# A change to a kernel

A Trainium2 kernel in raw Bass. Each change is traced through the code before it is run; then its result is given, and at the end why.

## The inputs

From the reference program:

~~~python
kernel_name = 'mk_rec_standalone_d1_rec_r8_165e10'
~~~

The reference program's inputs, by name, type and shape:

~~~text
r_dense_x: float32 [2048, 13]
r_sparse_off: int32 [26, 2048]
L0_rec_sparse_idx: int32 [26, 2048]
L0_rec_emb_tables: float32 [26, 12500, 64]
L0_rec_W_bot0: float32 [13, 512]
L0_rec_b_bot0: float32 [512]
L0_rec_W_bot1: float32 [512, 256]
L0_rec_b_bot1: float32 [256]
L0_rec_W_bot2: float32 [256, 64]
L0_rec_b_bot2: float32 [64]
L0_rec_W_top0: float32 [415, 512]
L0_rec_b_top0: float32 [512]
L0_rec_W_top1: float32 [512, 256]
L0_rec_b_top1: float32 [256]
L0_rec_W_top2: float32 [256, 1]
L0_rec_b_top2: float32 [1]
~~~

## The kernel

This version passes the check below.

~~~python
from contextlib import ExitStack
import concourse.bass as bass
from concourse import mybir
F32 = mybir.dt.float32
BF16 = mybir.dt.bfloat16
F16 = mybir.dt.float16
I32 = mybir.dt.int32
ALU = mybir.AluOpType
ACT = mybir.ActivationFunctionType
AX = mybir.AxisListType
P = 128
T = 26
FEA = T + 1
ROWS = 12500
D = 64
B = 2048
NB = B // P
HALF = B // 2
STEPS = 2 * NB - 1
DENSE, H0, H1 = 13, 512, 256
Y0, Y1 = 512, 256
CH = 256
NCH = B // CH
HCH = CH // 2
QUAD = 4
NJ = (T + QUAD - 1) // QUAD
FPAD = 32
SUB = 4
UNITS = HCH // (SUB * QUAD)
GB = 2 * SUB * QUAD
BANK = 512
BEATS = 8
ROWS_LEFT = NB + NB // 2 - 1
LAG = NB - 2
def build(nc, off, idx, tables, xT, Wb0, bb0, Wb1, bb1, Wb2, bb2, Wt0, bt0, Wt1, bt1, Wt2, bt2, out):
    with ExitStack() as ctx:
        def sb(name, shape, dt=F32):
            return ctx.enter_context(nc.sbuf_tensor(name, shape, dt))
        def sem(name):
            return ctx.enter_context(nc.semaphore(name))
        featT = sb("featT", [P, FEA * HALF])
        wt0 = sb("wt0", [P, NJ, Y0])
        z = sb("z", [P, 2, NJ, 2, HCH])
        x_sb = sb("x_sb", [DENSE, B])
        staged = sb("staged", [P, 2, GB, FPAD])
        NR = NB * D
        loop = sb("loop", [P, 2 * NR + 16 * P + NR])
        ge_lo = sb("ge_lo", [P, NB, P], BF16)
        eq_hi = sb("eq_hi", [P, NB, NB], BF16)
        lt_hi = sb("lt_hi", [P, NB, NB], BF16)
        lo_all = sb("lo_all", [P, (T + 1) * NB], F16)
        hi_all = sb("hi_all", [P, (T + 1) * NB], F16)
        lo_slot = sb("lo_slot", [P, NB])
        idx_all = sb("idx_all", [P, (T + 2) * NB], I32)
        idx_slot = sb("idx_slot", [P, 2, NB], I32)
        seg = sb("seg", [P, 2, NB])
        k_row = sb("k_row", [1, T * 32], I32)
        ident = sb("ident", [P, P])
        iota_l = sb("iota_l", [P, P], BF16)
        ones = sb("ones", [P, P], BF16)
        zeros = sb("zeros", [P, P], BF16)
        iota_h = sb("iota_h", [P, NB])
        bag_base = sb("bag_base", [P, NB])
        wt2 = sb("wt2", [P, Y1 // P])
        bias = sb("bias", [P, 16])
        cb0, cb1, cb2, ct0, ct1, ct2 = 0, 4, 6, 7, 11, 13
        def parts(tile, *widths):
            at, found = 0, []
            for w in widths:
                found.append(tile[:, at:at + w])
                at += w
            return found
        rows, member, pooled = parts(loop, 2 * NR, 16 * P, NR)
        rows = rows.rearrange("p (a r) -> p a r", a=2)
        member = member.rearrange("p (s b) -> p s b", b=P)
        top0, top1, wt1, y_out = parts(loop, Y0 // P * CH, Y1 // P * CH, Y0 // P * Y1, 2 * CH)
        top0 = top0.rearrange("p (m c) -> p m c", c=CH)
        top1 = top1.rearrange("p (m c) -> p m c", c=CH)
        wt1 = wt1.rearrange("p (k n) -> p k n", n=Y1)
        early = z[:, :, :, :, :].rearrange("p s n h b -> p (s n h b)")
        wb0, wb1, wb2, hid0, hid1 = parts(early, H0, H0 // P * H1, H1 // P * D, H0 // P * CH, H1 // P * CH)
        wb1 = wb1.rearrange("p (k n) -> p k n", n=H1)
        wb2 = wb2.rearrange("p (k n) -> p k n", n=D)
        hid0 = hid0.rearrange("p (m c) -> p m c", c=CH)
        hid1 = hid1.rearrange("p (m c) -> p m c", c=CH)
        wb0 = wb0[0:DENSE, :]
        late = featT[:, (FEA - 8) * HALF:]
        TN = T * NB
        PW = STEPS + LAG
        (thr_raw, thr_i, lo_i, hi_i, idx_raw, idx_base, passed, block_end, k_of_step, k_int, off0, thr) = parts(
            late, B, TN, TN, TN, TN, TN, (NB - 1) * PW, NB, 32, 32, 1, B + 1)
        thr_raw, thr_i, lo_i, hi_i, idx_raw, idx_base, k_int = (
            x.bitcast(I32) for x in (thr_raw, thr_i, lo_i, hi_i, idx_raw, idx_base, k_int))
        thr_raw, passed, k_of_step, k_int, off0, thr = (x[0:T, :] for x in (thr_raw, passed, k_of_step, k_int, off0, thr))
        ps = ctx.enter_context(nc.psum_tensor("ps", [P, 8 * BANK], F32))
        def bank(n, k=1):
            return ps[:, n * BANK:(n + k) * BANK]
        COUNTS = bank(3)[:, 0:NB]
        ACC = (0, 4)
        off_in, idx_in, w_in, x_in = sem("off_in"), sem("idx_in"), sem("w_in"), sem("x_in")
        top_in = sem("top_in")
        consts_ready = sem("consts_ready")
        pool_step = sem("pool_step")
        dve_step = sem("dve_step")
        idx_ready = sem("idx_ready")
        thr_ready = sem("thr_ready")
        thr_turned = sem("thr_turned")
        digit_ready = sem("digit_ready")
        hot_ready = sem("hot_ready")
        counts_ready = sem("counts_ready")
        seg_ready = sem("seg_ready")
        kint_ready = sem("kint_ready")
        krow_in = sem("krow_in")
        slot_ready = sem("slot_ready")
        rows_in = [[sem(f"rows_in_{par}{h}") for h in "ab"] for par in ("even_", "odd_")]
        member_ready = sem("member_ready")
        member_used = sem("member_used")
        acc_read = sem("acc_read")
        turned = sem("turned")
        turned_read = sem("turned_read")
        mlp_made = sem("mlp_made")
        mlp_read = sem("mlp_read")
        pads_ready = sem("pads_ready")
        staged_ready = sem("staged_ready")
        gram_made = sem("gram_made")
        gram_act = sem("gram_act")
        gram_dve = sem("gram_dve")
        x_placed = sem("x_placed")
        top_made = sem("top_made")
        top_read = sem("top_read")
        out_done = [sem("out_done_a"), sem("out_done_b")]
        pool_held, dve_held, pe_held = sem("pool_held"), sem("dve_held"), sem("pe_held")
        block = ctx.enter_context(nc.Block())
        def stair_registers(engine_type, t):
            _, ks = nc.values_load_multi_w_load_instructions(
                k_row[0:1, bass.ds(t * 32, STEPS)], engines=(engine_type,), min_val=0, max_val=NB - 1,
                skip_runtime_bounds_check_because="k is a count of at most 15 blocks")
            return [nc.s_assert_within(k, max(0, s - NB + 1), min(NB - 1, s),
                                       skip_runtime_bounds_check_because="the staircase stays within the blocks")
                    for s, k in enumerate(ks)]
        def beat_steps(u):
            return range(4 * u, min(4 * u + 4, STEPS))
        def copy_unit(eng, copy, cs, done, unit):
            eng.wait_ge(gram_made, unit + 5)
            slot, par, col = (unit // UNITS) % 2, unit % 2, unit % UNITS * SUB * QUAD
            for c in cs:
                for m in range(QUAD):
                    n = len(range(1 + m, FEA, QUAD))
                    first = c * T + m
                    src = ps[32 * c:32 * c + 32, (4 + 2 * par) * BANK:(6 + 2 * par) * BANK].rearrange(
                        "p (h g j) -> p h g j", h=2, g=SUB)[:, :, :, first:first + (n - 1) * QUAD + 1:QUAD]
                    dst = z[32 * m:32 * m + 32, slot, 0:n, :, col + c:col + SUB * QUAD:QUAD]
                    last = copy(dst.rearrange("p n h g -> p h g n"), src)
            last.then_inc(done, 1)
        def stage_batch(batch):
            nc.vector.wait_ge(gram_made, 2 * batch + 2)
            by_bag = featT[:, :].rearrange("p (f b) -> p f b", f=FEA)
            nc.vector.tensor_copy(staged[:, batch % 2, :, 0:FEA],
                                  by_bag[:, :, batch * GB:(batch + 1) * GB].rearrange("p f b -> p b f")
                                  ).then_inc(staged_ready, 1)
        def gram_unit(unit):
            pe = nc.tensor
            if unit % 2 == 0:
                pe.wait_ge(staged_ready, unit // 2 + 1)
            pe.wait_ge(gram_act, unit + 1)
            pe.wait_ge(gram_dve, unit + 1)
            for g in range(SUB):
                for half in range(2):
                    b0 = SUB * QUAD * (unit % 2) + QUAD * g
                    four = staged[D * half:D * half + D, unit // 2 % 2, b0:b0 + QUAD, :]
                    at = (4 + 2 * (unit % 2) + half) * BANK + g * P
                    last = pe.matmul(ps[:, at:at + QUAD * T], four.rearrange("p b f -> p (b f)"),
                                     four[:, :, 1:FEA], start=True, stop=True)
            last.then_inc(gram_made, 1)
        MLP_TILES = (0, 1, 2, 3), (4, 5, 6)
        @block.sync
        def _(sp):
            sp.dma_start(idx_raw, idx).then_inc(idx_in, 16)
            sp.dma_start(thr_raw, off).then_inc(off_in, 16)
            sp.dma_start(x_sb[:, :], xT).then_inc(x_in, 16)
            sp.dma_start(wb0, Wb0).then_inc(x_in, 16)
            sp.dma_start(wb1, Wb1.rearrange("(k p) n -> p k n", p=P)).then_inc(x_in, 16)
            sp.dma_start(wb2, Wb2.rearrange("(k p) n -> p k n", p=P)).then_inc(x_in, 16)
            for col, vec, n, w in ((cb0, bb0, H0, P), (cb1, bb1, H1, P), (cb2, bb2, D, D),
                                   (ct0, bt0, Y0, P), (ct1, bt1, Y1, P), (ct2, bt2, 1, 1)):
                sp.dma_start(bias[0:w, col:col + n // w], vec).then_inc(w_in, 16)
            sp.dma_start(wt2[:, :], Wt2).then_inc(w_in, 16)
            sp.dma_start(wt0[:, :, :], Wt0).then_inc(w_in, 16)
            sp.wait_ge(kint_ready, 1)
            sp.dma_start(k_row[0:1, :].rearrange("a (t s) -> a t s", t=T), k_int).then_inc(krow_in, 16)
            sp.wait_ge(turned_read, T + 2)
            sp.dma_start(wt1, Wt1.rearrange("(k p) n -> p k n", p=P)).then_inc(top_in, 16)
            answer = out.rearrange("a (h c b) -> a c h b", h=2, c=NCH)
            for c in range(NCH):
                sp.wait_ge(top_read, 7 * (c + 1))
                sp.dma_start(answer[:, c], y_out[0:1, (c % 2) * CH:(c % 2 + 1) * CH].rearrange(
                    "a (h b) -> a h b", h=2)).then_inc(out_done[c % 2], 16)
            sp.wait_ge(out_done[0], 16 * NCH // 2)
            sp.wait_ge(out_done[1], 16 * NCH // 2)
        W_IN = 8 * 16
        @block.gpsimd
        def _(pool):
            g = nc.gpsimd
            small = dict(channel_multiplier=0, allow_small_or_imprecise_dtypes=True)
            g.iota(idx_base, [[ROWS, T], [0, NB]], base=0, channel_multiplier=0).then_inc(consts_ready, 1)
            g.memset(ident[:, :], 0.0).then_inc(pool_step, 1)
            pool.wait_ge(pool_step, 1)
            g.affine_select(out=ident[:, :], in_=ident[:, :], compare_op=ALU.not_equal, fill=1.0, base=0,
                            pattern=[[-1, P]], channel_multiplier=1).then_inc(consts_ready, 1)
            g.iota(block_end, [[P, NB]], base=P, **small).then_inc(consts_ready, 1)
            g.iota(iota_l[:, :], [[1, P]], base=0, **small).then_inc(consts_ready, 1)
            g.iota(iota_h[:, :], [[1, NB]], base=0, **small).then_inc(consts_ready, 1)
            g.iota(bag_base[:, :], [[P, NB]], base=0, **small).then_inc(consts_ready, 1)
            g.memset(ones[:, :], 1.0).then_inc(consts_ready, 1)
            g.memset(zeros[:, :], 0.0).then_inc(consts_ready, 1)
            g.memset(staged[:, :, :, :], 0.0).then_inc(pads_ready, 1)
            table_rows = tables.rearrange("t r d -> (t r) d")
            with pool.Fori(0, T // 2) as it:
                for par in range(2):
                    for h in range(2):
                        pool.wait_ge(slot_ready, 4 * it + 2 * par + h + 1)
                        pool.sem_inc(pool_held, 1)
                        for k in range(h * NB // 2, (h + 1) * NB // 2):
                            g.indirect_dma_start(
                                rows[:, par, k * D:(k + 1) * D], None, table_rows,
                                bass.IndirectOffsetOnAxis(ap=idx_slot[:, par, k:k + 1], axis=0),
                            ).then_inc(rows_in[par][h], 16)
        CONSTS = 8
        @block.vector
        def _(dve):
            v = nc.vector
            chain = [0]
            def link(ins):
                chain[0] += 1
                ins.then_inc(dve_step, 1)
                dve.wait_ge(dve_step, chain[0])
            dve.wait_ge(idx_in, 16)
            dve.wait_ge(consts_ready, 1)
            v.memset(idx_all[:, TN:], 0)
            v.tensor_tensor(idx_all[:, 0:TN], idx_raw, idx_base, ALU.add).then_inc(idx_ready, 1)
            v.memset(pooled, 0.0).then_inc(acc_read, 1)
            dve.wait_ge(off_in, 16)
            v.memset(lo_all[:, TN:], 0.0)
            v.memset(hi_all[:, TN:], 0.0)
            v.memset(thr[:, 0:1], 0.0)
            v.memset(thr[:, B:B + 1], float(B))
            v.tensor_copy(off0, thr_raw[:, 0:1])
            link(v.tensor_copy(thr[:, 1:B], thr_raw[:, 1:B]))
            s = B // 2
            while s:
                n = B // (2 * s)
                mid = thr[:, s:s + (n - 1) * 2 * s + 1:2 * s]
                left = thr[:, 0:(n - 1) * 2 * s + 1:2 * s]
                right = thr[:, 2 * s:2 * s + (n - 1) * 2 * s + 1:2 * s]
                link(v.tensor_tensor(mid, mid, left, ALU.max))
                link(v.tensor_tensor(mid, mid, right, ALU.min))
                s //= 2
            link(v.tensor_scalar(off0, off0, 0.0, None, ALU.max))
            v.tensor_tensor(thr[:, 0:1], off0, thr[:, 1:2], ALU.min).then_inc(thr_ready, 1)
            dve.wait_ge(consts_ready, CONSTS)
            table = passed.rearrange("p (k j) -> p k j", k=NB - 1)
            v.memset(table[:, :, 0:LAG + 1], 0.0)
            v.memset(table[:, :, LAG + NB:], 1.0)
            starts = thr[:, P:B:P].rearrange("p (k j) -> p k j", k=1).broadcast_to([T, NB - 1, NB - 1])
            ends = block_end[0:T, 0:NB - 1].rearrange("p (k j) -> p k j", j=1).broadcast_to([T, NB - 1, NB - 1])
            link(v.tensor_tensor(table[:, :, LAG + 1:LAG + NB], starts, ends, ALU.is_ge))
            diagonal = passed[:, LAG:LAG + (NB - 1) * (PW - 1)].rearrange("p (k s) -> p s k", k=NB - 1)
            v.memset(k_int, 0)
            link(v.tensor_reduce(k_of_step[:, 0:STEPS], diagonal[:, 0:STEPS, :], AX.X, ALU.add))
            v.tensor_copy(k_int[:, 0:STEPS], k_of_step[:, 0:STEPS]).then_inc(kint_ready, 1)
            dve.wait_ge(thr_turned, 1)
            link(v.tensor_copy(thr_i.rearrange("p (t c) -> p c t", t=T),
                               bank(0)[:, 0:TN].rearrange("p (c t) -> p c t", t=T)))
            link(v.tensor_scalar(lo_i, thr_i, P - 1, None, ALU.bitwise_and))
            link(v.tensor_scalar(hi_i, thr_i, 7, None, ALU.arith_shift_right))
            link(v.tensor_copy(lo_all[:, 0:TN], lo_i))
            link(v.tensor_copy(hi_all[:, 0:TN], hi_i))
            def digits(t):
                hi = hi_all[:, bass.ds(t * NB, NB)].rearrange("p (c h) -> p c h", h=1).broadcast_to([P, NB, NB])
                io = iota_h[:, :].rearrange("p (c h) -> p c h", c=1).broadcast_to([P, NB, NB])
                v.tensor_tensor(eq_hi[:, :, :], hi, io, ALU.is_equal)
                v.tensor_tensor(lt_hi[:, :, :], hi, io, ALU.is_lt)
                v.tensor_copy(lo_slot[:, :], lo_all[:, bass.ds(t * NB, NB)]).then_inc(digit_ready, 1)
                dve.wait_ge(digit_ready, t + 1)
                dve.sem_inc(dve_held, 1)
            def low_digit(c):
                return v.tensor_scalar(ge_lo[:, c, :], iota_l[:, :], lo_slot[:, c:c + 1], None, ALU.is_ge)
            def find_seg(par, t):
                dve.wait_ge(counts_ready, t + 1)
                v.tensor_scalar(seg[:, par, :], COUNTS, -1.0, None, ALU.add).then_inc(seg_ready, 1)
            digits(0)
            for c in range(NB):
                last = low_digit(c)
            last.then_inc(hot_ready, 1)
            find_seg(0, 0)
            def table_sums(par, t):
                ks = stair_registers(mybir.EngineType.DVE, t)
                dve.wait_ge(seg_ready, t + 1)
                dve.sem_inc(dve_held, 1)
                for u in range(BEATS):
                    s1 = beat_steps(u)[-1]
                    seen = STEPS * t + STEPS + (s1 - 16) + 1 if s1 >= 16 else STEPS * t + min(s1 + 16, STEPS - 1) + 1
                    dve.wait_ge(member_used, seen)
                    dve.sem_inc(dve_held, 1)
                    for s in beat_steps(u):
                        last = v.tensor_scalar(member[:, s % 16, :], iota_l[:, :], bag_base[:, bass.ds(ks[s] * -1 + s, 1)],
                                               seg[:, par, bass.ds(ks[s], 1)], ALU.add, ALU.is_equal)
                    last.then_inc(member_ready, 1)
                    if u == 0:
                        digits(t + 1)
                    for c in (2 * u, 2 * u + 1):
                        last = low_digit(c)
                    if u == BEATS - 1:
                        last.then_inc(hot_ready, 1)
                find_seg(1 - par, t + 1)
            dve.wait_ge(krow_in, 16)
            with dve.Fori(0, T // 2) as it:
                for par in range(2):
                    table_sums(par, 2 * it + par)
            dve.wait_ge(pads_ready, 1)
            dve.wait_ge(turned_read, T + 2)
            stage_batch(0)
            for unit in range(NCH * UNITS):
                if unit % 2 == 0 and unit + 2 < NCH * UNITS:
                    stage_batch(unit // 2 + 1)
                if unit % UNITS == 0 and unit >= 2 * UNITS:
                    dve.wait_ge(top_made, 7 * (unit // UNITS - 2) + 4)
                copy_unit(dve, v.tensor_copy, (3,), gram_dve, unit)
        @block.scalar
        def _(act):
            a = nc.scalar
            def hand_indices(par, t, h):
                w = NB // 2
                a.copy(idx_slot[:, par, h * w:(h + 1) * w],
                       idx_all[:, bass.ds(t * NB + h * w, w)]).then_inc(slot_ready, 1)
            def mlp_tile(c, half, i):
                act.wait_ge(mlp_made, 7 * c + 7 * NCH // 2 * half + i + 1)
                src = bank(6 + i % 2)[:, 0:CH]
                if i < 4:
                    a.activation(hid0[:, i, :], src, ACT.Relu, bias=bias[:, cb0 + i:cb0 + i + 1]).then_inc(mlp_read, 1)
                elif i < 6:
                    a.activation(hid1[:, i - 4, :], src, ACT.Relu,
                                 bias=bias[:, cb1 + i - 4:cb1 + i - 3]).then_inc(mlp_read, 1)
                else:
                    a.activation(featT[D * half:D * half + D, bass.ds(c * CH, CH)], src[0:D, :],
                                 ACT.Relu, bias=bias[0:D, cb2:cb2 + 1]).then_inc(mlp_read, 1)
            def copy_turned(par, t):
                act.wait_ge(turned, t + 1)
                a.copy(featT[:, bass.ds(t * HALF, HALF)], bank(ACC[par], 2)).then_inc(turned_read, 1)
            def table(par, t, tile=None):
                tiles = MLP_TILES[par] if tile else ()
                for i in tiles[:1]:
                    tile(i)
                copy_turned(1 - par, t)
                for i in tiles[1:3]:
                    tile(i)
                act.wait_ge(member_used, t * STEPS + STEPS + ROWS_LEFT)
                hand_indices(par, t + 2, 0)
                for i in tiles[3:]:
                    tile(i)
                act.wait_ge(member_used, t * STEPS + 2 * STEPS)
                hand_indices(par, t + 2, 1)
                a.copy(pooled.rearrange("p (j h d) -> p h j d", h=2, d=D),
                       bank(ACC[par], 2).rearrange("p (h j d) -> p h j d", h=2, d=D)).then_inc(acc_read, 1)
            act.wait_ge(idx_ready, 1)
            for par in range(2):
                for h in range(2):
                    hand_indices(par, par, h)
            act.wait_ge(w_in, W_IN)
            act.wait_ge(thr_turned, 1)
            for half in range(2):
                with act.Fori(0, NCH // 2) as c:
                    for par in range(2):
                        table(par, NCH * half + 2 * c + par, lambda i: mlp_tile(c, half, i))
            with act.Fori(NCH, T // 2) as it:
                for par in range(2):
                    table(par, 2 * it + par)
            copy_turned(1, T)
            def top_tile(c, i):
                act.wait_ge(top_made, 7 * c + i + 1)
                if i < 4:
                    a.activation(top0[:, i, :], bank(i)[:, 0:CH], ACT.Relu,
                                 bias=bias[:, ct0 + i:ct0 + i + 1]).then_inc(top_read, 1)
                elif i < 6:
                    a.activation(top1[:, i - 4, :], bank(i - 4)[:, 0:CH], ACT.Relu,
                                 bias=bias[:, ct1 + i - 4:ct1 + i - 3]).then_inc(top_read, 1)
                else:
                    if c >= 2:
                        act.wait_ge(out_done[c % 2], 16 * (c // 2))
                    a.activation(y_out[0:1, (c % 2) * CH:(c % 2 + 1) * CH], bank(2)[0:1, 0:CH], ACT.Sigmoid,
                                 bias=bias[0:1, ct2:ct2 + 1]).then_inc(top_read, 1)
            for c in range(NCH):
                if c >= 2:
                    act.wait_ge(top_made, 7 * (c - 2) + 4)
                for half in range(2):
                    last = a.copy(z[D:P, c % 2, NJ - 1, half, :],
                                  featT[D * half:D * half + D, c * HCH:(c + 1) * HCH])
                last.then_inc(x_placed, 1)
                for u in range(UNITS):
                    copy_unit(act, a.copy, (0, 1, 2), gram_act, UNITS * c + u)
                    if c and u:
                        top_tile(c - 1, u - 1)
            for i in range(7):
                top_tile(NCH - 1, i)
        @block.tensor
        def _(pe):
            mm = nc.tensor.matmul
            pe.sem_inc(member_used, STEPS)
            pe.sem_inc(turned_read, 1)
            pe.sem_inc(mlp_read, 1)
            pe.sem_inc(gram_made, 4)
            pe.sem_inc(gram_act, 2)
            pe.sem_inc(gram_dve, 2)
            pe.wait_ge(consts_ready, CONSTS)
            pe.wait_ge(thr_ready, 1)
            for c in range(NB):
                last = nc.tensor.transpose(bank(0)[:, c * T:(c + 1) * T], thr[:, c * P:(c + 1) * P], ident[0:T, 0:T])
            last.then_inc(thr_turned, 1)
            def count(t):
                pe.wait_ge(hot_ready, t + 1)
                for c in range(NB):
                    mm(COUNTS, ones[:, :], lt_hi[:, c, :], start=(c == 0), stop=False)
                for c in range(NB):
                    last = mm(COUNTS, ge_lo[:, c, :], eq_hi[:, c, :], start=False, stop=(c == NB - 1))
                last.then_inc(counts_ready, 1)
            count(0)
            def top_tile(c, i):
                zc = z[:, c % 2].rearrange("p n h b -> p n (h b)")
                if i == 0:
                    pe.wait_ge(x_placed, c + 1)
                    pe.wait_ge(gram_act, UNITS * (c + 1) + 2)
                    pe.wait_ge(gram_dve, UNITS * (c + 1) + 2)
                    if c == 0:
                        pe.wait_ge(top_in, 16)
                if i < 4:
                    if c:
                        pe.wait_ge(top_read, 7 * (c - 1) + (5, 6, 7, 4)[i])
                    dst = bank(i)[:, 0:CH]
                    pairs = [(wt0[:, n, i * P:(i + 1) * P], zc[:, n]) for n in range(NJ)]
                else:
                    pe.wait_ge(top_read, 7 * c + (4, 4, 6)[i - 4])
                    if i < 6:
                        dst = bank(i - 4)[:, 0:CH]
                        pairs = [(wt1[:, k, (i - 4) * P:(i - 3) * P], top0[:, k, :]) for k in range(Y0 // P)]
                    else:
                        dst = bank(2)[0:1, 0:CH]
                        pairs = [(wt2[:, k:k + 1], top1[:, k, :]) for k in range(Y1 // P)]
                for k, (weights, moving) in enumerate(pairs):
                    last = mm(dst, weights, moving, start=(k == 0), stop=(k == len(pairs) - 1))
                last.then_inc(top_made, 1)
            def mlp_tile(c, half, i):
                n7 = 7 * c + 7 * NCH // 2 * half
                pe.wait_ge(mlp_read, n7 + (1, 1, 2, 3, 5, 5, 7)[i])
                if i < 4:
                    pe.sem_inc(pe_held, 1)
                dst = bank(6 + i % 2)[:, 0:CH]
                if i < 4:
                    mm(dst, wb0[:, i * P:(i + 1) * P], x_sb[:, bass.ds(half * HALF + c * CH, CH)],
                       start=True, stop=True).then_inc(mlp_made, 1)
                elif i < 6:
                    for k in range(H0 // P):
                        last = mm(dst, wb1[:, k, (i - 4) * P:(i - 3) * P], hid0[:, k, :],
                                  start=(k == 0), stop=(k == H0 // P - 1))
                    last.then_inc(mlp_made, 1)
                else:
                    for k in range(H1 // P):
                        last = mm(dst[0:D, :], wb2[:, k, :], hid1[:, k, :], start=(k == 0), stop=(k == H1 // P - 1))
                    last.then_inc(mlp_made, 1)
            def turn(par, t):
                pe.wait_ge(acc_read, t + 1)
                for j in range(NB // 2):
                    last = nc.tensor.transpose(bank(ACC[par], 2)[:, j * P:(j + 1) * P],
                                               pooled[:, j * P:(j + 1) * P], ident[:, :])
                last.then_inc(turned, 1)
            def table(par, it, t, tile=None):
                ks = stair_registers(mybir.EngineType.PE, t)
                acc = ACC[par]
                pe.wait_ge(turned_read, t + 1)
                for h in range(2):
                    mm(bank(acc + h)[:, 0:D], zeros[:, :], zeros[:, 0:D], start=True, stop=False, skip_group_check=True)
                pe.wait_ge(rows_in[par][0], 128 * it + 128)
                for u in range(BEATS):
                    if u == 2:
                        turn(1 - par, t)
                        pe.wait_ge(rows_in[par][1], 128 * it + 128)
                    pe.wait_ge(member_ready, t * BEATS + u + 1)
                    for s in beat_steps(u):
                        mm(ps[:, bass.ds(ks[s] * -D + (s * D + acc * BANK), D)], member[:, s % 16, :],
                           rows[:, par, bass.ds(ks[s] * D, D)], start=False, stop=(s == STEPS - 1),
                           skip_group_check=True).then_inc(member_used, 1)
                    if tile and u % 2 == 0 and u // 2 < len(MLP_TILES[par]):
                        tile(MLP_TILES[par][u // 2])
                count(t + 1)
            pe.wait_ge(krow_in, 16)
            pe.wait_ge(x_in, 64)
            pe.wait_ge(w_in, W_IN)
            for half in range(2):
                with pe.Fori(0, NCH // 2) as c:
                    for par in range(2):
                        table(par, NCH // 2 * half + c, NCH * half + 2 * c + par, lambda i: mlp_tile(c, half, i))
            with pe.Fori(NCH, T // 2) as it:
                for par in range(2):
                    table(par, it, 2 * it + par)
            turn(1, T)
            for c in range(NCH):
                for u in range(UNITS):
                    gram_unit(UNITS * c + u)
                    if c and u:
                        top_tile(c - 1, u - 1)
            for i in range(7):
                top_tile(NCH - 1, i)
_INS = ["off", "idx", "tables", "xT", "Wb0", "bb0", "Wb1", "bb1", "Wb2", "bb2", "Wt0", "bt0", "Wt1", "bt1", "Wt2", "bt2"]
def kernel(r_dense_x, r_sparse_off, L0_rec_sparse_idx, L0_rec_emb_tables, L0_rec_W_bot0, L0_rec_b_bot0,
           L0_rec_W_bot1, L0_rec_b_bot1, L0_rec_W_bot2, L0_rec_b_bot2, L0_rec_W_top0, L0_rec_b_top0,
           L0_rec_W_top1, L0_rec_b_top1, L0_rec_W_top2, L0_rec_b_top2):
    import numpy as np
    import concourse.bacc as bacc
    from concourse.bass_utils import run_bass_kernel_spmd as run
    def column(vec, w):
        return np.ascontiguousarray(np.asarray(vec).reshape(-1, w).T)
    w0 = np.asarray(L0_rec_W_top0)
    wt0 = np.zeros((P, NJ, Y0), w0.dtype)
    row = D
    for i in range(FEA):
        for j in range(i + 1, FEA):
            wt0[32 * ((j - 1) % QUAD) + i, (j - 1) // QUAD] = w0[row]
            row += 1
    wt0[D:P, NJ - 1] = w0[0:D]
    data = {
        "off": np.asarray(r_sparse_off),
        "idx": np.ascontiguousarray(np.asarray(L0_rec_sparse_idx).reshape(T, NB, P).transpose(2, 0, 1).reshape(P, T * NB)),
        "tables": np.asarray(L0_rec_emb_tables),
        "xT": np.ascontiguousarray(np.asarray(r_dense_x).T),
        "Wb0": np.asarray(L0_rec_W_bot0), "bb0": column(L0_rec_b_bot0, P),
        "Wb1": np.asarray(L0_rec_W_bot1), "bb1": column(L0_rec_b_bot1, P),
        "Wb2": np.asarray(L0_rec_W_bot2), "bb2": column(L0_rec_b_bot2, D),
        "Wt0": wt0, "bt0": column(L0_rec_b_top0, P),
        "Wt1": np.asarray(L0_rec_W_top1), "bt1": column(L0_rec_b_top1, P),
        "Wt2": column(L0_rec_W_top2, P), "bt2": column(L0_rec_b_top2, 1),
    }
    nc = bacc.Bacc("TRN2", target_bir_lowering=False, num_devices=1)
    args = [nc.dram_tensor(n, data[n].shape, mybir.dt.from_np(data[n].dtype), kind="ExternalInput").ap() for n in _INS]
    out = nc.dram_tensor("out", (1, B), F32, kind="ExternalOutput").ap()
    build(nc, *args, out)
    result = run(nc, [data], core_ids=[0])
    return result.results[0]["out"].reshape(B)
~~~

## The check

Each version is built for the chip and then run in the instruction-level simulator with its race detector on. The run must end, and the outputs must be finite and agree with the reference within bounds. A version can fail by a data race, a semaphore race, a deadlock, NaN or inf, wrong values, a read of memory that it has not written, or a refusal by the build. The simulator fills memory that was never written with NaN and refuses most reads of bytes that still belong to an earlier tile.

## Change 1, to the kernel above

~~~diff
--- before.py
+++ after.py
@@ -42,7 +42,8 @@
         wt0 = sb("wt0", [P, NJ, Y0])
         z = sb("z", [P, 2, NJ, 2, HCH])
         x_sb = sb("x_sb", [DENSE, B])
-        staged = sb("staged", [P, 2, GB, FPAD])
+        still = sb("still", [P, 2, GB, FPAD])
+        moving = sb("moving", [P, 2, GB // QUAD, 2, QUAD, T])
         NR = NB * D
         loop = sb("loop", [P, 2 * NR + 16 * P + NR])
         ge_lo = sb("ge_lo", [P, NB, P], BF16)
@@ -120,8 +121,8 @@
         turned_read = sem("turned_read")
         mlp_made = sem("mlp_made")
         mlp_read = sem("mlp_read")
-        pads_ready = sem("pads_ready")
-        staged_ready = sem("staged_ready")
+        staged_dve = sem("staged_dve")
+        staged_act = sem("staged_act")
         gram_made = sem("gram_made")
         gram_act = sem("gram_act")
         gram_dve = sem("gram_dve")
@@ -148,30 +149,33 @@
                     n = len(range(1 + m, FEA, QUAD))
                     first = c * T + m
                     src = ps[32 * c:32 * c + 32, (4 + 2 * par) * BANK:(6 + 2 * par) * BANK].rearrange(
-                        "p (h g j) -> p h g j", h=2, g=SUB)[:, :, :, first:first + (n - 1) * QUAD + 1:QUAD]
+                        "p (g h j) -> p h g j", h=2, g=SUB)[:, :, :, first:first + (n - 1) * QUAD + 1:QUAD]
                     dst = z[32 * m:32 * m + 32, slot, 0:n, :, col + c:col + SUB * QUAD:QUAD]
                     last = copy(dst.rearrange("p n h g -> p h g n"), src)
             last.then_inc(done, 1)
-        def stage_batch(batch):
-            nc.vector.wait_ge(gram_made, 2 * batch + 2)
-            by_bag = featT[:, :].rearrange("p (f b) -> p f b", f=FEA)
-            nc.vector.tensor_copy(staged[:, batch % 2, :, 0:FEA],
-                                  by_bag[:, :, batch * GB:(batch + 1) * GB].rearrange("p f b -> p b f")
-                                  ).then_inc(staged_ready, 1)
+        def features(first, half=None):
+            rows_of = slice(0, P) if half is None else slice(D * half, D * half + D)
+            return featT[rows_of, first * HALF:].rearrange("p (f b) -> p b f", b=HALF)
+        def stage_moving(copy, batch, half):
+            bags = features(1, half)[:, batch * GB:(batch + 1) * GB]
+            return copy(moving[D * half:D * half + D, batch % 2, :, half],
+                        bags.rearrange("p (g b) f -> p g b f", b=QUAD))
         def gram_unit(unit):
             pe = nc.tensor
             if unit % 2 == 0:
-                pe.wait_ge(staged_ready, unit // 2 + 1)
+                pe.wait_ge(staged_dve, unit // 2 + 1)
+                pe.wait_ge(staged_act, unit // 2 + 1)
             pe.wait_ge(gram_act, unit + 1)
             pe.wait_ge(gram_dve, unit + 1)
+            slot = unit // 2 % 2
             for g in range(SUB):
-                for half in range(2):
-                    b0 = SUB * QUAD * (unit % 2) + QUAD * g
-                    four = staged[D * half:D * half + D, unit // 2 % 2, b0:b0 + QUAD, :]
-                    at = (4 + 2 * (unit % 2) + half) * BANK + g * P
-                    last = pe.matmul(ps[:, at:at + QUAD * T], four.rearrange("p b f -> p (b f)"),
-                                     four[:, :, 1:FEA], start=True, stop=True)
+                group = SUB * (unit % 2) + g
+                at = (4 + 2 * (unit % 2)) * BANK + 2 * P * g
+                last = pe.matmul(ps[:, at:at + 2 * P].rearrange("p (h j) -> p h j", h=2)[:, :, 0:QUAD * T],
+                                 still[:, slot, QUAD * group:QUAD * (group + 1)].rearrange("p b f -> p (b f)"),
+                                 moving[:, slot, group].rearrange("p h b f -> p h (b f)"), start=True, stop=True)
             last.then_inc(gram_made, 1)
+        MLP_FROM = T // 2 - NCH
         MLP_TILES = (0, 1, 2, 3), (4, 5, 6)
         @block.sync
         def _(sp):
@@ -213,7 +217,6 @@
             g.iota(bag_base[:, :], [[P, NB]], base=0, **small).then_inc(consts_ready, 1)
             g.memset(ones[:, :], 1.0).then_inc(consts_ready, 1)
             g.memset(zeros[:, :], 0.0).then_inc(consts_ready, 1)
-            g.memset(staged[:, :, :, :], 0.0).then_inc(pads_ready, 1)
             table_rows = tables.rearrange("t r d -> (t r) d")
             with pool.Fori(0, T // 2) as it:
                 for par in range(2):
@@ -234,6 +237,9 @@
                 chain[0] += 1
                 ins.then_inc(dve_step, 1)
                 dve.wait_ge(dve_step, chain[0])
+            v.memset(still[:, :, :, FEA:], 0.0)
+            v.memset(moving[0:D, :, :, 1], 0.0)
+            v.memset(moving[D:P, :, :, 0], 0.0)
             dve.wait_ge(idx_in, 16)
             dve.wait_ge(consts_ready, 1)
             v.memset(idx_all[:, TN:], 0)
@@ -317,12 +323,15 @@
             with dve.Fori(0, T // 2) as it:
                 for par in range(2):
                     table_sums(par, 2 * it + par)
-            dve.wait_ge(pads_ready, 1)
+            def stage(batch):
+                dve.wait_ge(gram_made, 2 * batch + 2)
+                v.tensor_copy(still[:, batch % 2, :, 0:FEA], features(0)[:, batch * GB:(batch + 1) * GB])
+                stage_moving(v.tensor_copy, batch, 0).then_inc(staged_dve, 1)
             dve.wait_ge(turned_read, T + 2)
-            stage_batch(0)
+            stage(0)
             for unit in range(NCH * UNITS):
                 if unit % 2 == 0 and unit + 2 < NCH * UNITS:
-                    stage_batch(unit // 2 + 1)
+                    stage(unit // 2 + 1)
                 if unit % UNITS == 0 and unit >= 2 * UNITS:
                     dve.wait_ge(top_made, 7 * (unit // UNITS - 2) + 4)
                 copy_unit(dve, v.tensor_copy, (3,), gram_dve, unit)
@@ -368,13 +377,13 @@
                     hand_indices(par, par, h)
             act.wait_ge(w_in, W_IN)
             act.wait_ge(thr_turned, 1)
+            with act.Fori(0, MLP_FROM) as it:
+                for par in range(2):
+                    table(par, 2 * it + par)
             for half in range(2):
                 with act.Fori(0, NCH // 2) as c:
                     for par in range(2):
-                        table(par, NCH * half + 2 * c + par, lambda i: mlp_tile(c, half, i))
-            with act.Fori(NCH, T // 2) as it:
-                for par in range(2):
-                    table(par, 2 * it + par)
+                        table(par, 2 * c + (2 * MLP_FROM + NCH * half + par), lambda i: mlp_tile(c, half, i))
             copy_turned(1, T)
             def top_tile(c, i):
                 act.wait_ge(top_made, 7 * c + i + 1)
@@ -389,6 +398,10 @@
                         act.wait_ge(out_done[c % 2], 16 * (c // 2))
                     a.activation(y_out[0:1, (c % 2) * CH:(c % 2 + 1) * CH], bank(2)[0:1, 0:CH], ACT.Sigmoid,
                                  bias=bias[0:1, ct2:ct2 + 1]).then_inc(top_read, 1)
+            def stage(batch):
+                act.wait_ge(gram_made, 2 * batch + 2)
+                stage_moving(a.copy, batch, 1).then_inc(staged_act, 1)
+            stage(0)
             for c in range(NCH):
                 if c >= 2:
                     act.wait_ge(top_made, 7 * (c - 2) + 4)
@@ -397,7 +410,10 @@
                                   featT[D * half:D * half + D, c * HCH:(c + 1) * HCH])
                 last.then_inc(x_placed, 1)
                 for u in range(UNITS):
-                    copy_unit(act, a.copy, (0, 1, 2), gram_act, UNITS * c + u)
+                    unit = UNITS * c + u
+                    if unit % 2 == 0 and unit + 2 < NCH * UNITS:
+                        stage(unit // 2 + 1)
+                    copy_unit(act, a.copy, (0, 1, 2), gram_act, unit)
                     if c and u:
                         top_tile(c - 1, u - 1)
             for i in range(7):
@@ -494,13 +510,14 @@
             pe.wait_ge(krow_in, 16)
             pe.wait_ge(x_in, 64)
             pe.wait_ge(w_in, W_IN)
+            with pe.Fori(0, MLP_FROM) as it:
+                for par in range(2):
+                    table(par, it, 2 * it + par)
             for half in range(2):
+                it0 = MLP_FROM + NCH // 2 * half
                 with pe.Fori(0, NCH // 2) as c:
                     for par in range(2):
-                        table(par, NCH // 2 * half + c, NCH * half + 2 * c + par, lambda i: mlp_tile(c, half, i))
-            with pe.Fori(NCH, T // 2) as it:
-                for par in range(2):
-                    table(par, it, 2 * it + par)
+                        table(par, c + it0, 2 * c + (2 * it0 + par), lambda i: mlp_tile(c, half, i))
             turn(1, T)
             for c in range(NCH):
                 for u in range(UNITS):
~~~

### Trace

1. Hunks in order.
 - `staged` becomes `still` [P,2,32,32] and `moving` [P,2,8,2,4,26].
 - `pads_ready` and `staged_ready` become `staged_dve` and `staged_act`.
 - `copy_unit` reads PSUM as (g h j) instead of (h g j).
 - `stage_batch` is replaced by `features`, `stage_moving` and a `stage` on each of two engines.
 - `gram_unit` issues one K=128 matmul per group into banks 4 to 7, in place of two K=64 ones.
 - `MLP_FROM` = 13 - 8 = 5 moves the bottom MLP from tables 0..15 to tables 10..25 on ACT and PE.
 - The pool memset goes, and DVE gains three memsets.
 - ACT gains `stage(0)` before its last loop and `stage(unit // 2 + 1)` inside it.

2. Space. `still` takes 8192 bytes, as `staged` did. `moving` takes 2\*8\*2\*4\*26\*4 = 13312. The large tensors are featT 110592, wt0 14336, z 14336, x_sb 8192, loop 20480 and ge_lo 4096. With the small ones the total is about 203,200 bytes per partition, against about 212,992 usable, so some 9.5 KiB remain.

3. Matmul shapes. The stationary operand is `still[:, slot, 4*group:4*group+4]`, 128 columns. The moving operand is [128, 2, 104], 208 columns. The output starts at `(4 + 2*(unit % 2))*BANK + 256*g`. For g=0 and g=1 it lies in the first bank at 0 and 256; for g=2 and g=3 in the second. Each spans 232 words, so none crosses a bank. `(g h j)` in `copy_unit` matches the layout `256*g + 128*h + j`.

4. Does block-diagonal `moving` have every byte written? DVE zeroes `moving[0:D,...,1]` and `moving[D:P,...,0]`. DVE's stage writes `[0:D,...,0]`, and ACT's writes `[D:P,...,1]`. The columns 27..31 of `still` are zeroed by `v.memset(still[:, :, :, FEA:], 0.0)` and 0..26 are copied. PE waits on both `staged_dve` and `staged_act`, so all four quarters are present. The memsets precede DVE's staged increment on the same queue and write disjoint bytes.

5. Copy shapes. `features(1, half)` is [64, 1024, 26]; 32 bags split to [64, 8, 4, 26]. The destination `moving[..., batch % 2, :, half]` is [64, 8, 4, 26]. Both operands start at partition 0 or 64. The `still` copy is [128, 32, 27] on both sides. Equal shapes, SBUF to SBUF.

6. Removed waits. `pads_ready` guarded the pool memset, which is gone. `CONSTS` = 8 still counts the iotas, ident, ones and zeros, because the removed memset incremented only `pads_ready`.

7. Reuse of the slots. `gram_made` starts at 4 by `pe.sem_inc(gram_made, 4)`. Batch 2 waits for 6, meaning units 0 and 1 are done, the last readers of slot 0. The last batch, 31, waits for 64, meaning units 0..59 are done, which covers batch 29. In ACT's loop, stage(2) precedes the copy of unit 2. It needs gram unit 1, whose `gram_act` wait of 2 is met by the initial credit. No cycle arises.

8. The MLP move. ACT's t is 2c + 10 + 8\*half + par, covering 10..25. PE's `it0` is 5 and then 9, giving the same t, and its rows wait is 128\*(c + it0) + 128. Tiles keep their order, so the `mlp_read` counts 7c + 28\*half + ... are unchanged. `wb0` through `hid1` live in `z`. The first z writes are ACT's x copy, after tile 6 of c=7 (which waits on `mlp_made`), and DVE's copy after gram unit 0, which follows the MLP on PE. Bank 6 is read by ACT's last tile 6 and written by gram unit 1, but PE has by then waited for `staged_act`, incremented by a later ACT instruction. These orders hold.

9. DVE's reads of featT. `dve.wait_ge(turned_read, T + 2)` needs 28: one credit from PE, 26 from tables 0..25, and one from `copy_turned(1, T)`. So DVE's `stage(0)` starts only after feature 26 is in featT. Feature 0, whose last piece is written by tile 6 in table 25, precedes that increment on ACT's queue.

10. ACT's reads of featT: what orders them? The sequence at the end of the loops is `copy_turned(1, T)`, then `stage(0)`. The first ends with `a.copy(featT[:, bass.ds(t * HALF, HALF)], bank(ACC[par], 2)).then_inc(turned_read, 1)` at t=26, writing columns 26\*1024 to 27\*1024 on all partitions. `stage(0)` does `act.wait_ge(gram_made, 2)` and then copies `features(1, 1)[:, 0:32]`, which includes feature 26, bags 0..31, on partitions 64..127. It reads bytes that the immediately preceding ACT instruction writes.

11. Could that wait close it? `gram_made` has been 4 since PE's start, so the value 2 is met long before, and no increment that meets it follows the copy. The other features are ordered: feature 25's copy precedes the `acc_read` increment that PE's `turn(1, T)` needs, and ACT then waits on `turned` ≥ 27. Only feature 26 has no semaphore between its write and its read. No `act.wait_ge(turned_read, ...)` is printed.

12. Does being on one engine suffice? ScalarE's queue is strict FIFO, yet the Trainium skill's VectorE page says that a same-engine read-after-write needs a semaphore: it measures stale tails between consecutive Vector ops, and a stale ScalarE accumulator output used as the next op's scale. FIFO issue is not visibility of the write. The kernel itself waits in every such place: `link` on DVE, `pool_step` for ident, `digit_ready` for `lo_slot`, `seg_ready` for `seg`. ACT's older self-read, the x copy from feature 0, is ordered through `acc_read`, `turn` and `turned`. The new one is not, so the suspicion stands.

13. Later ACT stages. stage(1) also waits for only 4, the initial credit. It reads feature 26 bags 32..63 and shares the fault. stage(2) waits for 6, which passes through PE's unit 1, hence `staged_dve` and `turned_read`, and is ordered.

14. Weighing. Shapes, space, semaphore counts and slot reuse close. The missing order between ACT's write of feature 26 and ACT's read in `stage(0)` holds on every schedule, so the race detector should report it before any output is compared. The forecast is a data race on featT.

Verdict before the run: it fails with a data race (chance of passing: 10 in 100).

### Result

The version failed with a data race.

~~~text
RaceCondition: Single-core race (core 0)
READ(featT) without proper synchronization with prior op WRITE(featT) which is Activation instruction #165, but this READ is only synchronized with Activation instructions through #164.
Prior Instruction I-2177 : ACT TensorCopy wait:S[turned]>=27 out=[dt.float32@featT_set+26624:[[27648, 128], [1, 1024]]] in=[dt.float32@ps_set+2048:[[4096, 128], [1, 1024]]]  update:S[turned_read]++1
Current Instruction I-2179 : ACT TensorCopy wait:S[gram_made]>=2 out=[dt.float32@moving_set+213096:[[3328, 64], [208, 8], [1, 104]]] in=[dt.float32@featT_set+1770496:[[27648, 64], [1, 32], [1024, 26]]]  update:S[staged_act]++1
~~~

## Trying a fix

Steps 10 to 12 found this fault. The message's Activation #165 is I-2177, `copy_turned(1, T)`, writing featT from column 27648 - 1024 = 26624; I-2179 is `stage(0)`, reading 26 features, synchronized only through #164. A repair must make ACT wait for that write; `turned_read` reaches T + 2 exactly there.

~~~diff
--- before.py
+++ after.py
@@ -402,4 +402,5 @@
                 act.wait_ge(gram_made, 2 * batch + 2)
                 stage_moving(a.copy, batch, 1).then_inc(staged_act, 1)
+            act.wait_ge(turned_read, T + 2)
             stage(0)
             for c in range(NCH):
~~~

The count is one credit, 26 copies in the tables and the last copy: 28, so T + 2 is met only when feature 26 has landed. The wait follows its increment on ACT and depends on nothing later, so it cannot deadlock; it also covers `stage(1)`. Slot reuse, PSUM layout and the moved MLP counts close on a recount. What remains is a fault that the first one hid in the gram or top stages, which seems unlikely. Chance of passing: 90 in 100.

The patched version passed the check.

The pass confirms that this wait supplies the missing order and that no second fault showed in the simulator; the patched version was not run on a chip. The patch cures the fault. It gives up only the chance that ACT starts `stage(0)` before its own last copy has completed, and keeps the split staging whole. The same wait inside ACT's `stage`, before the copy, would also do, but would be repeated for each batch.

## Why change 1 failed

The rule comes from the message: issue order on ScalarE does not order a read after a write. Before the change the staging read stood on DVE, behind `dve.wait_ge(turned_read, T + 2)`, and ACT took only feature 0 from featT.

For ScalarE, the Trainium skill's VectorE page measures a stale read of an accumulator output used as the next op's scale. Harm on a chip from a plain ScalarE copy that is reread was not run and stays unclear.

The trace in hindsight. The forecast before the run was right. Steps 10 and 11 decided it, and both hold.

Step 8 is false in a label: "tile 6 of c=7". In `act.Fori(0, NCH // 2) as c` the index runs 0..3, so the last tile 6 belongs to c=3 with half=1; the ordering claimed there still holds.

Step 13's second unordered read, `stage(1)`, is not in the message; the patched version lacks it, since the new wait precedes both on ACT's queue. The pass of the patched version, which adds one line, settles for the simulator the doubts on space, shapes, banks and the MLP move.

To carry over. When part of a staging read moves to the engine that also writes the source, check that a wait or an explicit drain orders the read after that engine's own last write, for example a wait on that write's semaphore or a chain of waits that passes through other engines. A wait already met by start-up credits orders only what came before those credits.
